# A change to a kernel

A Trainium2 kernel in raw Bass. Each change is traced through the code before it is run; then its result is given, and at the end why.

## The inputs

From the reference program:

~~~python
kernel_name = 'mk_xattn_ffn_d4_seqx_r8_6f6f52'
~~~

The reference program's inputs, by name, type and shape:

~~~text
x: float32 [4, 256, 256]
ctx_2048: float32 [4, 256, 256]
mask_BxSx4224_bf0: bool [4, 256, 528]
L0_xattn_Wq: float32 [256, 256]
L0_xattn_Wk: float32 [64, 256]
L0_xattn_Wv: float32 [64, 256]
L0_xattn_Wfc: float32 [256, 256]
L0_xattn_bfc: float32 [256]
L0_ffn_gate_w: float32 [256, 8]
L0_ffn_w1: float32 [8, 256, 128]
L0_ffn_b1: float32 [8, 128]
L0_ffn_w2: float32 [8, 128, 256]
L0_ffn_b2: float32 [8, 256]
L0_ffn_shared_w1: float32 [256, 256]
L0_ffn_shared_b1: float32 [256]
L0_ffn_shared_w2: float32 [256, 256]
L0_ffn_shared_b2: float32 [256]
L1_xattn_wq: float32 [256, 256]
L1_xattn_wk: float32 [256, 256]
L1_xattn_wv: float32 [256, 256]
L1_xattn_wo: float32 [256, 256]
L1_ffn_w1: float32 [1024, 256]
L1_ffn_w2: float32 [256, 1024]
L2_xattn_Wq: float32 [256, 256]
L2_xattn_Wk: float32 [256, 256]
L2_xattn_Wv: float32 [256, 256]
L2_ffn_W_fc: float32 [1024, 256]
L2_ffn_W_proj: float32 [256, 1024]
L3_xattn_Wq: float32 [256, 256]
L3_xattn_bq: float32 [256]
L3_xattn_Wkv: float32 [256, 512]
L3_xattn_bkv: float32 [512]
L3_xattn_Wp: float32 [256, 256]
L3_xattn_bp: float32 [256]
L3_ffn_router_w: float32 [256, 8]
L3_ffn_w1: float32 [8, 256, 1024]
L3_ffn_w2: float32 [8, 512, 256]
L3_ffn_w_gate: float32 [256, 1024]
L3_ffn_w_up: float32 [256, 1024]
L3_ffn_w_down: float32 [1024, 256]
~~~

## The kernel

This version passes the check below. Parts that the changes do not touch are left out, as marked.

~~~python
from contextlib import ExitStack
import numpy as np
import concourse.bass as bass
from concourse import mybir
F32 = mybir.dt.float32
BF16 = mybir.dt.bfloat16
U8, U16 = mybir.dt.uint8, mybir.dt.uint16
U32 = mybir.dt.uint32
I32 = mybir.dt.int32
ACT = mybir.ActivationFunctionType
ALU = mybir.AluOpType
AX = mybir.AxisListType
P = 128
BATCH, SEQ, D = 4, 256, 256
TOK = BATCH * SEQ
NT = TOK // P
NC = D // P
HALF = TOK // 2
# ... lines 19 to 21 left out
class Core:
    def __init__(self, nc, ctx):
        self.nc, self.ctx, self.serial, self.used, self.old = nc, ctx, 0, [], []
        self.X = self.sb(ctx, "X", [P, NT, D], F32)
        self.XN = self.sb(ctx, "XN", [P, NT, D], F32)
        self.XT = self.sb(ctx, "XT", [P, NC, TOK], F32)
        self.W2E = self.sb(ctx, "W2E", [P, 8, 4 * D], F32)
        both = self.W2E[:, :, :].rearrange("p e n -> p (e n)")
# ... lines 30 to 37 left out
        self.PS = ctx.enter_context(nc.psum_tensor("PS", [P, 8, 512], F32))
# ... lines 39 to 42 left out
    def sb(self, ctx, name, shape, dt):
        self.serial += 1
        return ctx.enter_context(self.nc.sbuf_tensor(f"sb_{name}_{self.serial}", shape, dt))
    def sem(self, name):
        self.serial += 1
        handle = self.nc.alloc_semaphore(f"{name}_{self.serial}")
        self.used.append(handle)
        return handle
# ... lines 51 to 60 left out
    def bank(self, b):
        return self.PS[:, b, :]
# ... lines 63 to 66 left out
        self.eng, self.sem, self.n = eng, sem, 0
# ... lines 68 to 112 left out
def layer_norm(core, weights, ahead=None, ahead_features=None, at_once=False):
# ... lines 114 to 120 left out
    with ExitStack() as ctx:
# ... lines 122 to 127 left out
        with nc.Block() as block:
# ... lines 129 to 162 left out
            def _(act):
                for half in range(2):
                    T = slice(HN * half, HN * half + HN)
# ... lines 166 to 176 left out
            def _(dve):
                for half in range(2):
                    T = slice(HN * half, HN * half + HN)
# ... lines 180 to 194 left out
def out_project(core, Wo, bias_dram):
# ... lines 196 to 198 left out
    with ExitStack() as ctx:
        BB = core.sb(ctx, "bias_all", [P, D], F32)
        with nc.Block() as block:
# ... lines 202 to 224 left out
            def _(act):
                act.preload_act_table_set("sqrt_and_others")
                for half in range(2):
                    act.wait_ge(transposed, 2 * half + 1)
                    act.activation(core.XT[:, 0, half * HALF:(half + 1) * HALF], core.bank(2 * half),
                                   ACT.Copy).then_inc(evacuated, 1)
            @block.vector
            def _(dve):
                for half in range(2):
                    dve.wait_ge(transposed, 2 * half + 2)
                    dve.tensor_copy(core.XT[:, 1, half * HALF:(half + 1) * HALF],
                                    core.bank(2 * half + 1)).then_inc(start, 1)
                dve.wait_ge(loaded, 16)
                for t in range(NT):
                    dve.tensor_tensor(core.X[:, t, :], core.X[:, t, :], BB[:, :], ALU.add).then_inc(biased, 1)
                for u in range(NT // 2):
                    dve.wait_ge(projected, u + 1)
                    dve.wait_ge(biased, 2 * u + 2)
                    dve.tensor_tensor(core.X[:, 2 * u:2 * u + 2, :],
                                      core.PS[:, 4 + u, :].rearrange("p (t d) -> p t d", d=D),
                                      core.X[:, 2 * u:2 * u + 2, :], ALU.add).then_inc(added, 1)
# ... lines 246 to 252 left out
def attention_l0(core, Wq, Wk, Wv, VE, q8, k8, ones_dram, scale, prefetch):
# ... lines 254 to 257 left out
    units = [("k", 0, KD, th) for th in range(2)] + [("q", c, P, th) for c in range(NC) for th in range(2)]
    NU = len(units)
# ... lines 260 to 263 left out
    shared = []
# ... lines 265 to 290 left out
    with ExitStack() as ctx:
# ... lines 292 to 307 left out
        with nc.Block() as block:
# ... lines 309 to 362 left out
            def _(pe):
                def wait_shared(event):
                    n = place_of[event]
                    if n >= 3:
                        kind, i = shared[n - 3]
                        pe.wait_ge({"max": maxed, "turn_max": max_out, "turn": normed}[kind], i + 1)
# ... lines 369 to 474 left out
            def _(act):
                def copy_max(n):
# ... lines 477 to 480 left out
                    act.activation(MT[:, h, :], core.bank_bf16(shared_bank(("turn_max", n)))[0:PARTS * PER, 0:HALF],
                                   ACT.Copy).then_inc(max_out, 1)
                def take_sum(s):
# ... lines 484 to 487 left out
                    act.activation(OS[:, g % 2, b * SEQ:(b + 1) * SEQ], core.PS[:, 4, 0:SEQ],
                                   ACT.Copy).then_inc(summed, 1)
                for n in range(NU + 1):
                    if n < NU:
                        m = units[n][2]
                        act.wait_ge(projected, n + 1)
                        act.activation(part(n, 0), core.PS[0:m, n, :], ACT.Copy).then_inc(high, 1)
                    if n >= 1:
                        u, m = n - 1, units[n - 1][2]
                        act.wait_ge(rest, u + 1)
                        act.activation(part(u, 1), R[0:m, u, :], ACT.Copy).then_inc(middle, 1)
# ... lines 499 to 513 left out
            def _(dve):
                def find_max(m):
                    g, b, j = m // MAXES, m % MAXES // PER, m % PER
                    dve.wait_ge(max_scored, m + 1)
                    dve.tensor_reduce(NM[:, g, 2 * b:2 * b + 2, j:j + 1],
                                      core.bank(shared_bank(("max", m))).rearrange("p (u k) -> p u k", k=SEQ),
                                      axis=AX.X, op=ALU.max, negate=True).then_inc(maxed, 1)
# ... lines 521 to 551 left out
        ins = pe.matmul(core.bank(bank), Wm[:, c, oc * P:(oc + 1) * P], src[:, c, th * HALF:(th + 1) * HALF],
                        start=(c == 0), stop=(c == NC - 1))
    return ins
def attention_l2(core, Wq, Wv, q8, k8, block_mean, zeros, eps, scale, ffn_weights):
# ... lines 556 to 561 left out
    units = [(name, oc, th) for oc in range(NC) for name in ("k", "q") for th in range(2)]
    NU = len(units)
# ... lines 564 to 572 left out
    (q_projected, v_projected, squared, meaned, logged, inverted, scaled, high, rest, middle,
     low, eps_set, mean_in, padded, cleared, ones, v_out, zeroed, stored_q0, stored_1,
     scored, exped, mixed, summed, turned, divided, normed, x_added) = (core.sem(n) for n in names)
    stored_k0 = [core.sem(f"stored_k0_{i}") for i in range(PARTS)]
    q_in, k_in = ([core.sem(f"{n}{i}") for i in range(RING)] for n in ("q_in", "k_in"))
    with ExitStack() as ctx:
# ... lines 579 to 604 left out
        SC = core.sb(ctx, "group_scale", [P, 32], BF16)
        with nc.Block() as block:
# ... lines 607 to 720 left out
            def _(pool):
# ... lines 722 to 750 left out
                for g in range(GROUPS):
# ... lines 752 to 764 left out
                    for half in range(2):
                        piece = lambda T: T[:, 4 * half:4 * half + 4, PER * R8 * g:PER * R8 * (g + 1)]
                        pool.wait_ge(normed, 2 * g + half + 1)
                        pool.tensor_tensor(piece(core.X), piece(core.X), piece(core.XN), ALU.add).then_inc(x_added, 1)
            @block.scalar
            def _(act):
# ... lines 771 to 779 left out
                for u in range(NU):
# ... lines 781 to 783 left out
                    act.activation(SD[:, u % 2, :], core.bank(mean_bank(u)), ACT.Ln, bias=EP[:, 0:1]).then_inc(logged, 1)
# ... lines 785 to 797 left out
            def _(dve):
                def norm(g):
                    for half in range(2):
                        O = core.bank(6 + half).rearrange("p (t j n) -> p t j n", j=PER, n=32)
# ... lines 802 to 835 left out
                def quantise_weights(i, m):
                    part_of = lambda T, k: T[:, k * QUARTER:(k + 1) * QUARTER]
                    if m < 4:
                        if m == 0:
                            dve.wait_ge(cast, i + 1)
                        dve.tensor_reduce(GS[:, 8 * m:8 * m + 8], by_group(part_of(WB, m)), axis=AX.X, op=ALU.add,
                                          apply_absolute_value=True).then_inc(reduced, 1)
                    elif m == 4:
# ... lines 844 to 846 left out
                        dve.tensor_scalar(SC[:, :], GS[:, :], 1.0 / GROUP, 1e-8, ALU.mult, ALU.max).then_inc(scaled_w, 1)
                    else:
                        k = (m - 5) % 4
                        dve.wait_ge(scaled_w, i + 1)
                        S = SC[:, 8 * k:8 * k + 8].unsqueeze(2).to_broadcast([P, 8, GROUP])
# ... lines 852 to 874 left out
                for t in range(NT):
                    dve.wait_ge(x_added, 2 * (GROUPS - 1) + t // 4 + 1)
                    core.row_stats(dve, t)
def moe_gelu(core, ctx, W1, W2, B1, B2, GW):
    nc = core.nc
    E, EX = 8, 10
    logits, taken, vmax, diff, ex, gated, turned, turned_out, up, acted, down, added, biased, completed = (core.sem(n) for n in (
        "logits", "taken", "vmax", "diff", "ex", "gated", "turned", "turned_out", "up", "acted", "down", "added",
        "biased", "completed"))
    units = [(e, th) for e in range(EX) for th in range(2)]
    NU = len(units)
# ... lines 886 to 891 left out
    G = core.sb(ctx, "gates", [P, NT, EX], F32)
    GT = core.sb(ctx, "gates_T", [EX, TOK], F32)
    H = core.sb(ctx, "hidden", [P, 2, HALF], F32)
    with nc.Block() as block:
        @block.tensor
        def _(pe):
            def go_down(u):
                e, th = units[u]
                pe.wait_ge(acted, u + 1)
                if u == 1:
                    pe.wait_ge(taken, 1)
                if u >= 2:
                    pe.wait_ge(added, 4 * (u - 1))
                for j in range(4):
                    ins = pe.matmul(core.PS[:, 4 + 2 * (u % 2) + j // 2, (j % 2) * D:(j % 2 + 1) * D],
                                    H[:, u % 2, j * P:(j + 1) * P], W2[:, e, :], start=True, stop=True)
                ins.then_inc(down, 1)
# ... lines 909 to 913 left out
            for u, (e, th) in enumerate(units):
                if u >= 4:
                    pe.wait_ge(acted, u - 3)
                for c in range(NC):
                    ins = pe.matmul(core.bank(u % 4), W1[:, c, e * P:(e + 1) * P],
                                    core.XT[:, c, th * HALF:(th + 1) * HALF], start=(c == 0), stop=(c == NC - 1))
                ins.then_inc(up, 1)
                if u >= 1:
                    go_down(u - 1)
            pe.wait_ge(gated, 1)
            pe.wait_ge(acted, NU - 2)
            for t in range(NT):
                ins = pe.transpose(core.PS[0:EX, t // 4, (t % 4) * P:(t % 4 + 1) * P], G[:, t, :], core.identf[:, :])
            ins.then_inc(turned, 1)
            go_down(NU - 1)
# ... lines 929 to 934 left out
        def _(act):
            act.wait_ge(diff, 1)
            act.activation(EG[:, :], DF[:, :], ACT.Exp).then_inc(ex, 1)
            for u, (e, th) in enumerate(units):
                act.wait_ge(up, u + 1)
                if u >= 2:
                    act.wait_ge(down, u - 1)
                act.activation(H[:, u % 2, :], core.bank(u % 4), ACT.Gelu, bias=B1[:, e:e + 1]).then_inc(acted, 1)
            act.wait_ge(turned, 1)
            act.activation(GT[0:EX, :], core.PS[0:EX, 0:2, :].rearrange("p b n -> p (b n)"), ACT.Copy
# ... lines 945 to 947 left out
        def _(dve):
# ... lines 949 to 961 left out
            chain(dve.tensor_scalar(DN[:, :], EG[:, :], 1.0, None, ALU.add))
# ... lines 963 to 965 left out
            for k, g in enumerate((G1, G2)):
# ... lines 967 to 969 left out
            chain(dve.memset(G[:, :, E:EX], 1.0))
            dve.tensor_tensor(G[:, :, 0:E], O[0][:, :, :], O[1][:, :, :], ALU.add).then_inc(gated, 1)
            dve.wait_ge(gated, 1)
            for u, (e, th) in enumerate(units):
                dve.wait_ge(down, u + 1)
                if u >= 2:
                    dve.wait_ge(added, 4 * (u - 1))
                for j in range(4):
                    t = 4 * th + j
                    dve.scalar_tensor_tensor(out=core.X[:, t, :],
                                             in0=core.PS[:, 4 + 2 * (u % 2) + j // 2, (j % 2) * D:(j % 2 + 1) * D],
                                             scalar=G[:, t, e:e + 1], in1=core.X[:, t, :],
                                             op0=ALU.mult, op1=ALU.add).then_inc(added, 1)
            dve.wait_ge(biased, 1)
            dve.wait_ge(added, 4 * NU)
            for b in range(4):
                dve.tensor_tensor(core.X[:, 2 * b:2 * b + 2, :], core.bank(b).rearrange("p (t d) -> p t d", d=D),
                                  core.X[:, 2 * b:2 * b + 2, :], ALU.add).then_inc(completed, 1)
            for t in range(NT):
                dve.wait_ge(completed, t // 2 + 1)
                core.row_stats(dve, t)
def route(core, ctx, GW, slots, bank):
    nc = core.nc
# ... lines 993 to 998 stand in the diff
    L = core.sb(ctx, "logit", [P, NT, E], F32)
    M8 = core.sb(ctx, "top", [P, NT, 8], F32)
    IX = core.sb(ctx, "top_index", [P, NT, 8], U32)
    IF = core.sb(ctx, "top_index_f", [P, NT, 8], F32)
    DF, EX, DN = (core.sb(ctx, n, [P, NT], F32) for n in ("gap", "gap_exp", "denominator"))
    O = [core.sb(ctx, f"onehot{k}", [P, NT, E], F32) for k in range(2)]
    MB = core.sb(ctx, "chosen", [P, NT, E], BF16)
    BEFORE = core.sb(ctx, "before", [P, P], F32)
    BEFORE_B = core.sb(ctx, "before_b", [P, P], BF16)
    ONES = core.sb(ctx, "ones", [P, P], BF16)
    NB = core.sb(ctx, "blocks_of", [P, E], F32)
    END = core.sb(ctx, "end", [P, E], F32)
    START = core.sb(ctx, "start", [P, E], F32)
    AT = core.sb(ctx, "slot_of_choice", [P, NT, E], F32)
    PICK = core.sb(ctx, "picked", [P, NT, E], F32)
    SF = core.sb(ctx, "slot_f", [P, NT], F32)
    BI = core.sb(ctx, "block_i", [P, BLOCKS], I32)
    BF = core.sb(ctx, "block_f", [P, BLOCKS], F32)
    EF = core.sb(ctx, "block_expert_f", [P, BLOCKS], F32)
    def pool_part(pool):
# ... lines 1019 to 1023 left out
        pool.iota(BI[:, :], pattern=[[1, BLOCKS]], base=0, channel_multiplier=0).then_inc(made, 1)
        pool.wait_ge(drawn, 2)
        pool.tensor_copy(BEFORE_B[:, :], BEFORE[:, :]).then_inc(made, 1)
    def pe_logits(pe):
        for t in range(NT):
            for c in range(NC):
                ins = pe.matmul(core.PS[:, bank, t * E:(t + 1) * E], core.XT[:, c, t * P:(t + 1) * P],
                                GW[:, c, :], start=(c == 0), stop=(c == NC - 1))
        ins.then_inc(logits, 1)
    def pe_counts(pe):
        pe.wait_ge(made, 3)
        pe.wait_ge(masked, 1)
        pe.matmul(core.PS[:, bank, 0:NT * E], BEFORE_B[:, :], MB[:, :, :].rearrange("p t e -> p (t e)"),
                  start=True, stop=False)
        for back in range(1, NT):
            pe.matmul(core.PS[:, bank, back * E:NT * E], ONES[:, :],
                      MB[:, 0:NT - back, :].rearrange("p t e -> p (t e)"), start=False, stop=(back == NT - 1))
        for t in range(NT):
            ins = pe.matmul(core.PS[:, bank, NT * E:NT * E + E], ONES[:, :], MB[:, t, :],
                            start=(t == 0), stop=(t == NT - 1))
        ins.then_inc(counted, 1)
    def act_part(act):
        act.wait_ge(diff, 1)
        act.activation(EX[:, :], DF[:, :], ACT.Exp).then_inc(ex, 1)
    chain = Chain(nc.vector, core.sem("dve_chain"))
    def dve_choose(dve):
        dve.wait_ge(logits, 1)
        chain(dve.tensor_copy(L[:, :, :], core.PS[:, bank, 0:NT * E].rearrange("p (t e) -> p t e", e=E)))
# ... lines 1052 to 1063 left out
        dve.tensor_tensor(MB[:, :, :], O[0][:, :, :], O[1][:, :, :], ALU.add).then_inc(masked, 1)
        dve.wait_ge(ex, 1)
        chain(dve.tensor_scalar(DN[:, :], EX[:, :], 1.0, None, ALU.add))
        chain(dve.reciprocal(G[0][:, :], DN[:, :]))
        chain(dve.tensor_tensor(G[1][:, :], EX[:, :], G[0][:, :], ALU.mult))
    def dve_place(dve):
        dve.wait_ge(made, 3)
        chain(dve.tensor_copy(BF[:, :], BI[:, :]))
        dve.wait_ge(counted, 1)
        chain(dve.tensor_scalar(NB[:, :], core.PS[:, bank, NT * E:NT * E + E], (P - 1) / 2.0, 1.0 / P, ALU.add, ALU.mult))
        chain(dve.tensor_scalar(NB[:, :], NB[:, :], MAGIC, MAGIC, ALU.add, ALU.subtract))
        chain(dve.tensor_copy(END[:, :], NB[:, :]))
        for e in range(1, E):
            chain(dve.tensor_tensor(END[:, e:e + 1], END[:, e - 1:e], NB[:, e:e + 1], ALU.add))
        chain(dve.tensor_tensor(START[:, :], END[:, :], NB[:, :], ALU.subtract))
        chain(dve.tensor_scalar(START[:, :], START[:, :], float(P), None, ALU.mult))
        chain(dve.tensor_tensor(AT[:, :, :], core.PS[:, bank, 0:NT * E].rearrange("p (t e) -> p t e", e=E),
                                START[:, :].unsqueeze(1).to_broadcast([P, NT, E]), ALU.add))
# ... lines 1082 to 1098 stand in the diff
    units = ([("shared", 0, k) for k in range(SC)] + [("block", None, b) for b in range(BLOCKS)]
# ... lines 1100 to 1128 stand in the diff
    with nc.Block() as block:
# ... lines 1130 to 1145 stand in the diff
                                            bass.IndirectOffsetOnAxis(ap=SLOT[k][:, t:t + 1], axis=0)
                                            ).then_inc(gathered[t], 16)
        @block.sync
        def _(sp):
            sp.wait_ge(scattered, 16 * 2 * NT)
            for b in range(BLOCKS):
                if b >= XRING:
# ... lines 1153 to 1159 stand in the diff
        def _(pe):
            expert = {}
            def turn_x(b):
                pe.wait_ge(x_in[b % XRING], 16 * (b // XRING + 1))
                if b >= 1:
                    pe.wait_ge(x_out, b)
                for c in range(NC):
                    ins = pe.transpose(core.PS[:, 4, c * P:(c + 1) * P], XB[:, b % XRING, c * P:(c + 1) * P],
                                       core.identf[:, :])
                ins.then_inc(x_turned, 1)
            def go_up(u):
                kind, half, i = units[u]
                if u >= 2:
                    pe.wait_ge(hidden, u - 1)
                if kind == "block":
                    if i == 0:
                        pe.wait_ge(routed, 1)
                    pe.wait_ge(x_out, i + 1)
                    expert[i] = pe.value_load(EB[0:1, i:i + 1], min_val=0, max_val=7)
                for side in range(2):
                    for c in range(NC):
                        if kind == "shared":
                            x = WGU[:, side, c, i * P:(i + 1) * P]
                            w = core.XT[:, c, half * HALF:(half + 1) * HALF]
                        else:
                            x = XBT[:, i % 2, c, :]
                            w = W1[:, bass.ds(expert[i], 1), (c * 2 + side) * HID:(c * 2 + side + 1) * HID
                                   ].rearrange("p e n -> p (e n)")
                        ins = pe.matmul(core.bank(2 * (u % 2) + side), x, w, start=(c == 0), stop=(c == NC - 1))
                ins.then_inc(up, 1)
            def turn_hidden(b):
# ... lines 1191 to 1232 stand in the diff
                    kind, half, i = units[n]
# ... lines 1234 to 1259 stand in the diff
            def merge(t):
                dve.wait_ge(gathered[t], 32)
                for k, Y in enumerate((Y1, Y2)):
                    if k:
# ... lines 1264 to 1292 stand in the diff
    with ExitStack() as ctx:
        QT = core.sb(ctx, "l1_QT", [P, NC, TOK], F32)
        KT = core.sb(ctx, "l1_KT", [P, NC, TOK], F32)
        VN = core.sb(ctx, "l1_VN", [P, NT, D], F32)
        VC = core.sb(ctx, "l1_VC", [P, NT, D], F32)
        OT = core.sb(ctx, "l1_OT", [P, NC, TOK], F32)
        E = core.sb(ctx, "l1_E", [P, 2, 2 * SEQ], F32)
        EN = core.sb(ctx, "l1_EN", [P, 2, 2 * SEQ], F32)
        ET = core.sb(ctx, "l1_ET", [P, 2, 4, P], F32)
        NM = core.sb(ctx, "l1_NM", [P, NT], F32)
        NB = core.sb(ctx, "l1_NB", [P, NT], F32)
        ZS = core.sb(ctx, "l1_ZS", [P, NT], F32)
        RZ = core.sb(ctx, "l1_RZ", [P, NT], F32)
        VF = core.sb(ctx, "l3_vf", [P, NC, TOK], F32)
# ... lines 1307 to 1311 left out
        with nc.Block() as block:
# ... lines 1313 to 1322 left out
            def _(pe):
                n = 0
                for Wm in (Wq, Wk):
                    for oc in range(NC):
                        for th in range(2):
                            if n >= 4:
                                pe.wait_ge(v3_out, (n - 4) // 2 + 1)
                            for c in range(NC):
                                ins = pe.matmul(core.bank(n), Wm[:, c, oc * P:(oc + 1) * P],
                                                core.XT[:, c, th * HALF:(th + 1) * HALF],
# ... lines 1333 to 1343 left out
            def copies():
                n = 0
                for T in (QT, KT):
                    for oc in range(NC):
                        for th in range(2):
                            yield n, T[:, oc, th * HALF:(th + 1) * HALF], core.bank(n)
                            n += 1
                for b in range(4):
                    yield 8 + b, VN[:, 2 * b:2 * b + 2, :], core.bank(b).rearrange("p (t d) -> p t d", d=D)
            @block.scalar
            def _(act):
# ... lines 1355 to 1357 left out
                for n, dst, src in copies():
                    if n % 2 == 0:
                        act.wait_ge(projected, n + 1)
                        act.activation(dst, src, ACT.Copy).then_inc(copied_a, 1)
# ... lines 1362 to 1372 left out
            def _(dve):
                chain = Chain(dve, core.sem("dve_chain"))
                dve.wait_ge(v3_out, NC)
                chain(dve.tensor_reduce(SV, VF[:, :, :], axis=AX.X, op=ALU.max, apply_absolute_value=True))
# ... lines 1377 to 1385 left out
        with nc.Block() as block:
            @block.tensor
            def _(pe):
                def scores(t):
# ... lines 1390 to 1392 left out
                    for half, T in enumerate((core.CT, KT)):
# ... lines 1394 to 1436 left out
            def _(act):
                for t in range(NT + 2):
                    if t < NT:
# ... lines 1440 to 1442 left out
                        act.activation(E[:, t % 2, :], core.bank(t % 2), ACT.Exp, bias=NB[:, t:t + 1], scale=scale,
                                       accum_out=ZS[:, t:t + 1]).then_inc(exped, 1)
                    if 1 <= t < NT + 1:
# ... lines 1446 to 1449 left out
                        act.activation(ET[:, u % 2].rearrange("p k q -> p (k q)"), core.bank(2 + u % 2),
                                       ACT.Copy).then_inc(turned_out, 1)
                act.preload_act_table_set("sqrt_and_others")
            @block.vector
            def _(dve):
# ... lines 1455 to 1459 left out
                def add(u):
                    dve.wait_ge(projected, u + 1)
                    dve.tensor_tensor(core.X[:, u, :], core.PS[:, 6 + u % 2, 0:D], core.X[:, u, :],
                                      ALU.add).then_inc(added, 1)
                for t in range(NT + 3):
                    if t < NT:
                        dve.wait_ge(scored, t + 1)
                        dve.reduce_max(NM[:, t:t + 1], core.bank(t % 2), axis=AX.X).then_inc(maxed, 1)
# ... lines 1468 to 1478 left out
                    if t >= 3:
                        add(t - 3)
# ... lines 1481 to 1485 left out
def ffn_ternary(core, W1, W2, Wk3, bk3, KB3):
    nc = core.nc
    HID = 4 * D
    HC = HID // P
    with ExitStack() as ctx:
# ... lines 1491 to 1502 left out
        H = core.sb(ctx, "h_all", [P, NT, HID], F32)
        G = core.sb(ctx, "g_once", [P, 2, HID], F32)
# ... lines 1505 to 1523 left out
        with nc.Block() as block:
# ... lines 1525 to 1555 left out
            def _(dve):
# ... lines 1557 to 1574 left out
                dve.tensor_scalar(XQ[:, :, :].rearrange("p t d -> p (t d)"), TMP[:, :], -MAGIC, None,
                                  ALU.add).then_inc(ready, 1)
# ... lines 1577 to 1580 left out
        up, once, twice, weights, squared, squared_v, maxed, rooted, rounded, quant, turned, turned_out, down, added = (
            core.sem(n) for n in ("up", "once", "twice", "weights", "squared", "squared_v", "maxed", "rooted",
                                  "rounded", "quant", "turned",
                                  "turned_out", "down", "added"))
        with nc.Block() as block:
            @block.tensor
            def _(pe):
                for t in range(NT):
# ... lines 1589 to 1594 left out
                    ins.then_inc(up, 1)
                for t in range(NT + 1):
# ... lines 1597 to 1604 left out
                    if t >= 1:
# ... lines 1606 to 1614 left out
                        ins.then_inc(down, 1)
            @block.scalar
            def _(act):
                for t in range(NT):
                    act.wait_ge(up, t + 1)
# ... lines 1620 to 1624 left out
                    act.activation(H[:, t, :], G[:, t % 2, :], ACT.Gelu).then_inc(twice, 1)
# ... lines 1626 to 1634 left out
                for t in range(NT):
                    act.wait_ge(turned, t + 1)
                    if t >= 2:
                        act.wait_ge(down, t - 1)
                    act.activation(HQT[:, t % 2].rearrange("p k q -> p (k q)"), core.bank_bf16(4 + t % 2),
                                   ACT.Copy).then_inc(turned_out, 1)
            @block.vector
            def _(dve):
# ... lines 1643 to 1658 left out
                for t in range(NT + 2):
                    if t < NT:
                        dve.tensor_scalar(H[:, t, :], H[:, t, :], st["f2"][:, t:t + 1], MAGIC,
                                          ALU.mult, ALU.add).then_inc(rounded, 1)
# ... lines 1663 to 1665 left out
                        dve.tensor_scalar(HQ[:, t % 2, :], H[:, t, :], -MAGIC, None, ALU.add).then_inc(quant, 1)
                    if t >= 2:
                        u = t - 2
                        dve.wait_ge(down, u + 1)
                        dve.scalar_tensor_tensor(out=core.X[:, u, :], in0=core.PS[:, 6 + u % 2, 0:D],
                                                 scalar=st["deq2"][:, u:u + 1], in1=core.X[:, u, :],
                                                 op0=ALU.mult, op1=ALU.add).then_inc(added, 1)
# ... lines 1673 to 1677 left out
def ffn_relu2(core, W1, W2, KB, k16, experts):
    nc = core.nc
    HID = 4 * D
    HC = HID // P
# ... lines 1682 to 1694 left out
    units = [(th, k) for th in range(2) for k in range(HC)]
    NU = len(units)
    down_bank = lambda t: core.PS[:, 3 + t // 2, (t % 2) * D:(t % 2 + 1) * D] if t < 4 else core.PS[
        :, (2, 5, 6, 7)[t - 4], 0:D]
    with ExitStack() as ctx:
        R = core.sb(ctx, "relu", [P, 2, HALF], F32)
        H = core.sb(ctx, "h", [P, 2, HC, HALF], F32)
# ... lines 1702 to 1711 left out
        pair = lambda T, b: T[:, 2 * b:2 * b + 2, :]
# ... lines 1713 to 1715 left out
        with nc.Block() as block:
# ... lines 1717 to 1741 left out
            def _(pe):
                def go_up(n):
# ... lines 1744 to 1749 left out
                    ins.then_inc(up, 1)
                def go_down(t, k):
                    return pe.matmul(down_bank(t).rearrange("p (c n) -> p c n", c=NC),
                                     H[:, t // 4, k, (t % 4) * P:(t % 4 + 1) * P], down_weights[:, :, k, :],
                                     start=(k == 0), stop=(k == HC - 1))
                def mean(th):
                    pe.wait_ge(pooled, HC * (th + 1))
# ... lines 1757 to 1762 left out
                pe.wait_ge(squared, HC)
                for j in range(4):
                    for k in range(HC):
                        ins = go_down(j, k)
                    ins.then_inc(down, 1)
# ... lines 1768 to 1773 left out
                for k in range(HC):
                    pe.wait_ge(squared, HC + k + 1)
                    for t in range(4, 8):
                        ins = go_down(t, k)
                        if k == HC - 1:
                            ins.then_inc(down, 1)
# ... lines 1780 to 1783 left out
            def _(pool):
                pool.memset(ONE[:, :], 1.0).then_inc(one_made, 1)
                for n, (th, k) in enumerate(units):
# ... lines 1787 to 1789 left out
                    else:
                        pool.wait_ge(pooled, n)
                        pool.tensor_tensor(SUM[:, th, :], SUM[:, th, :], S4[:, n % 2, :], ALU.add).then_inc(pooled, 1)
            @block.scalar
            def _(act):
                def root(th):
                    T = slice(4 * th, 4 * th + 4)
                    act.wait_ge(eps_added, th + 1)
                    act.activation(RS[:, T], MS[:, T], ACT.Sqrt).then_inc(rooted, 1)
                for n in range(NU + 1):
                    if n < NU:
                        act.wait_ge(up, n + 1)
                        if n >= 2:
                            act.wait_ge(squared, n - 1)
                        act.activation(R[:, n % 2, :], core.bank(n % 2), ACT.Relu).then_inc(relued, 1)
                    if n >= 1:
# ... lines 1806 to 1810 left out
                        act.activation(S4[:, u % 2, :], H[:, th, k, :], ACT.Square).then_inc(quart, 1)
                    for b in range(NT // 2):
                        if n == 12:
                            act.wait_ge(k_back, b + 1)
                            act.activation(pair(KP[:, 0], b), pair(KB, b), ACT.Copy).then_inc(k_high, 1)
                        if n == 13:
                            act.wait_ge(k_rest, b + 1)
                            act.activation(pair(KP[:, 1], b), pair(KR, b), ACT.Copy).then_inc(k_middle, 1)
# ... lines 1819 to 1821 left out
            def _(dve):
# ... lines 1823 to 1852 left out
                for n, (th, k) in enumerate(units):
                    dve.wait_ge(relued, n + 1)
                    dve.tensor_tensor(H[:, th, k, :], R[:, n % 2, :], R[:, n % 2, :], ALU.mult).then_inc(squared, 1)
                    key_step(n)
                for th in range(2):
                    T = slice(4 * th, 4 * th + 4)
# ... lines 1859 to 1864 left out
                    for t in range(4 * th, 4 * th + 4):
                        dve.wait_ge(down, t + 1)
                        dve.scalar_tensor_tensor(out=core.X[:, t, :], in0=down_bank(t), scalar=RS[:, t:t + 1],
                                                 in1=core.X[:, t, :], op0=ALU.mult, op1=ALU.add).then_inc(added, 1)
# ... lines 1869 to 1873 left out
def attention_l3(core, Wq, bq, ks, VI, SQS, experts, all_experts, spare):
# ... lines 1875 to 1882 left out
    units = [(h, t) for h in range(HEADS) for t in range(NT)]
    NU = len(units)
# ... lines 1885 to 1892 left out
    with ExitStack() as ctx:
# ... lines 1894 to 1906 left out
        S = lambda u: core.PS[:, 2 * (u % SRING):2 * (u % SRING) + 2, :].rearrange("p b n -> p (b n)")
# ... lines 1908 to 1917 left out
        with nc.Block() as block:
# ... lines 1919 to 2003 left out
            def _(act):
                for half in range(2):
                    act.wait_ge(q_turned, 2 * half + 1)
                    act.activation(QT[:, 0, half * HALF:(half + 1) * HALF], core.bank_bf16(4 + 2 * half)[:, 0:HALF],
                                   ACT.Copy).then_inc(out_a, 1)
# ... lines 2009 to 2017 left out
            def _(dve):
                for half in range(2):
                    dve.wait_ge(projected, half + 1)
                    dve.tensor_tensor(half_of(QF, half), core.PS[:, 2 * half:2 * half + 2, :].rearrange(
                        "p b (u d) -> p (b u) d", d=D), bq.unsqueeze(1).to_broadcast([P, 4, D]), ALU.add).then_inc(q_copied, 1)
# ... lines 2023 to 2041 left out
                for n in range(NU + LAG + 1):
                    if n < NU:
                        dve.wait_ge(scored, n + 1)
                        dve.tensor_reduce(NM[:, n:n + 1], S(n), axis=AX.X, op=ALU.max, negate=True).then_inc(maxed, 1)
                        h, t = units[n]
                        dve.wait_ge(maxed, n + 1)
                        dve.tensor_scalar(NB[:, n:n + 1], NM[:, n:n + 1], scale_of(h, t), LN255,
                                          ALU.mult, ALU.add).then_inc(biased, 1)
# ... lines 2050 to 2062 left out
def layers_kernel(nc, dram, scratch, out):
    with ExitStack() as ctx:
        core = Core(nc, ctx)
        slot = [0]
        def place(specs):
            W = core.W[slot[0] % 2]
            slot[0] += 1
            at, views, loads = 0, {}, []
# ... lines 2071 to 2090 left out
        layer_norm(core, loads, at_once=True)
# ... lines 2092 to 2126 left out
        layer_norm(core, loads, ahead_features=Wv3)
# ... lines 2128 to 2138 left out
        layer_norm(core, loads, ahead_features=w["L2WkT"])
# ... lines 2140 to 2157 left out
        WD = core.sb(ctx, "L3wd", [P, 8, D], F32)
        WGU = core.W[0][:, 0:4 * TOK].rearrange("p (s c n) -> p s c n", s=2, c=NC)
        shared = [(router[:, :, :], dram["L3router"].rearrange("(c p) n -> p c n", p=P)),
# ... lines 2161 to 2178 left out
def kernel(**inputs):
# ... lines 2180 to 2210 left out
    dram = {k: nc.dram_tensor(k, v.shape, mybir.dt.from_np(v.dtype), kind="ExternalInput").ap()
# ... lines 2212 to 2221 left out
~~~

## The check

Each version is built for the chip and then run in the instruction-level simulator with its race detector on. The run must end, and the outputs must be finite and agree with the reference within bounds. A version can fail by a data race, a semaphore race, a deadlock, NaN or inf, wrong values, a read of memory that it has not written, or a refusal by the build. The simulator fills memory that was never written with NaN and refuses most reads of bytes that still belong to an earlier tile.

## Change 1, to the kernel above

~~~diff
--- before.py
+++ after.py
@@ -993,6 +993,7 @@
     E, BLOCKS = 8, slots // P
     logits, vmax, diff, ex, masked, counted, drawn, made, routed = (core.sem(n) for n in (
         "logits", "vmax", "diff", "ex", "masked", "counted", "drawn", "made", "routed"))
+    placed = core.sem("placed")
     G = [core.sb(ctx, f"gate{k}", [P, NT], F32) for k in range(2)]
     SLOT = [core.sb(ctx, f"slot{k}", [P, NT], U32) for k in range(2)]
     EB = core.sb(ctx, "block_expert", [P, BLOCKS], I32)
@@ -1082,17 +1083,18 @@
         for k in range(2):
             chain(dve.tensor_tensor(PICK[:, :, :], AT[:, :, :], O[k][:, :, :], ALU.mult))
             chain(dve.tensor_reduce(SF[:, :], PICK[:, :, :], axis=AX.X, op=ALU.add))
-            chain(dve.tensor_copy(SLOT[k][:, :], SF[:, :]))
+            dve.tensor_copy(SLOT[k][:, :], SF[:, :]).then_inc(placed, 1)
+            dve.wait_ge(placed, k + 1)
         chain(dve.tensor_scalar(EF[:, :], BF[:, :], END[:, 0:1], None, ALU.is_ge))
         for e in range(1, E - 1):
             chain(dve.scalar_tensor_tensor(out=EF[:, :], in0=BF[:, :], scalar=END[:, e:e + 1], in1=EF[:, :],
                                            op0=ALU.is_ge, op1=ALU.add))
         dve.tensor_copy(EB[:, :], EF[:, :]).then_inc(routed, 1)
-    return G, SLOT, EB, routed, pe_logits, pe_counts, act_part, dve_choose, dve_place, pool_part
+    return G, SLOT, EB, placed, routed, pe_logits, pe_counts, act_part, dve_choose, dve_place, pool_part
 def moe_silu(core, ctx, W1, WGU, WD, GW, xs, ys, out):
     nc = core.nc
     HID, HC = 512, 4
-    G, SLOT, EB, routed, pe_logits, pe_counts, act_route, dve_choose, dve_place, pool_route = route(
+    G, SLOT, EB, placed, routed, pe_logits, pe_counts, act_route, dve_choose, dve_place, pool_route = route(
         core, ctx, GW, xs.shape[0], 4)
     BLOCKS = EB.shape[1]
     SC = 2 * HC
@@ -1100,29 +1102,24 @@
              + [("shared", 1, k) for k in range(SC)])
     NU = len(units)
     block_unit = lambda b: SC + b
-    downs_at = [[] for n in range(NU + 2)]
-    for b in range(BLOCKS):
-        downs_at[block_unit(b) + 2].append(("block", b))
-    for t in range(4):
-        downs_at[SC - 1].append(("shared", t))
-        downs_at[NU + 1].append(("shared", 4 + t))
-    downs = [d for at in downs_at for d in at]
-    down_count = {d: i + 1 for i, d in enumerate(downs)}
+    shared_index = lambda n: n if n < SC else n - BLOCKS
+    SHARED_BANKS = ((6, 7), (6, 4))
     XRING, YRING = 4, 3
     XB = core.sb(ctx, "block_x", [P, XRING, D], F32)
     XBT = core.sb(ctx, "block_xT", [P, 2, NC, P], F32)
     H = core.sb(ctx, "hidden", [P, 2, HID], F32)
     HT = core.sb(ctx, "hidden_T", [P, 2, HC, P], F32)
-    HS = core.sb(ctx, "shared_hidden_T", [P, SC, HALF], F32)
+    HS = core.sb(ctx, "shared_hidden_T", [P, 2, HALF], F32)
     YB = core.sb(ctx, "block_y", [P, YRING, D], F32)
     def hidden_of(n):
         kind, half, i = units[n]
-        return HS[:, i, :] if kind == "shared" else H[:, i % 2, :]
+        return HS[:, i % 2, :] if kind == "shared" else H[:, i % 2, :]
     Y1 = core.XN
     Y2 = W1[:, 0, :].rearrange("p (t d) -> p t d", d=D)
-    (scattered, x_turned, x_out, up, silued, hidden, h_turned, h_out, down, y_out, merged) = (
+    (scattered, x_turned, x_out, up, silued, hidden, h_turned, h_out, down, y_out, merged, shared_down,
+     x_added) = (
         core.sem(n) for n in ("scattered", "x_turned", "x_out", "up", "silued", "hidden", "h_turned", "h_out",
-                              "down", "y_out", "merged"))
+                              "down", "y_out", "merged", "shared_down", "x_added"))
     x_in = [core.sem(f"x_in{i}") for i in range(XRING)]
     y_stored = [core.sem(f"y_stored{i}") for i in range(YRING)]
     gathered = [core.sem(f"gathered{t}") for t in range(NT)]
@@ -1130,16 +1127,16 @@
         @block.gpsimd
         def _(pool):
             pool_route(pool)
-            pool.wait_ge(routed, 1)
             pool.wait_ge(core.xs_cleared, 16)
-            for t in range(NT):
-                for k in range(2):
+            for k in range(2):
+                pool.wait_ge(placed, k + 1)
+                for t in range(NT):
                     pool.indirect_dma_start(xs, bass.IndirectOffsetOnAxis(ap=SLOT[k][:, t:t + 1], axis=0),
                                             core.XN[:, t, :], None).then_inc(scattered, 16)
             pool.wait_ge(scattered, 16 * 2 * NT)
             for r in range(YRING):
                 pool.wait_ge(y_stored[r], 16 * ((BLOCKS - 1 - r) // YRING + 1))
-            pool.wait_ge(down, down_count[("block", BLOCKS - 1)])
+            pool.wait_ge(down, BLOCKS)
             for t in range(NT):
                 for k, Y in enumerate((Y1, Y2)):
                     pool.indirect_dma_start(Y[:, t, :], None, ys,
@@ -1153,7 +1150,10 @@
                     sp.wait_ge(x_turned, b - XRING + 1)
                 sp.dma_start(XB[:, b % XRING, :], xs[b * P:(b + 1) * P, :]).then_inc(x_in[b % XRING], 16)
             for t in range(NT):
-                sp.wait_ge(merged, 2 * (t + 1))
+                if t < NT // 2:
+                    sp.wait_ge(merged, 2 * (t + 1))
+                else:
+                    sp.wait_ge(x_added, NT // 2 + 1 + t - NT // 2)
                 sp.dma_start(out[t * P:(t + 1) * P, :], core.X[:, t, :]).then_inc(core.out_stored, 16)
             sp.wait_ge(core.out_stored, 16 * NT)
         @block.tensor
@@ -1191,42 +1191,58 @@
                 pe.wait_ge(hidden, block_unit(b) + 1)
                 if b >= 2:
                     pe.wait_ge(h_out, b - 1)
+                if b == 1:
+                    pe.wait_ge(x_added, NT // 2)
                 for k in range(HC):
                     ins = pe.transpose(core.PS[:, 5 + b % 2, k * P:(k + 1) * P], H[:, b % 2, k * P:(k + 1) * P],
                                        core.identf[:, :])
                 ins.then_inc(h_turned, 1)
-            def go_down(kind, i):
-                if down_count[(kind, i)] >= 2:
-                    pe.wait_ge(y_out, down_count[(kind, i)] - 1)
-                if kind == "shared":
-                    pe.wait_ge(hidden, SC if i < 4 else NU)
-                    for k in range(SC):
-                        ins = pe.matmul(core.PS[:, 7, 0:D], HS[:, k, (i % 4) * P:(i % 4 + 1) * P], WD[:, k, :],
-                                        start=(k == 0), stop=(k == SC - 1))
+            def go_down(b):
+                if b == 0:
+                    pe.wait_ge(x_added, NT // 2)
                 else:
-                    pe.wait_ge(h_out, i + 1)
-                    for k in range(HC):
-                        w = core.W2E[:, bass.ds(expert[i], 1), k * D:(k + 1) * D].rearrange("p e n -> p (e n)")
-                        ins = pe.matmul(core.PS[:, 7, 0:D], HT[:, i % 2, k, :], w, start=(k == 0), stop=(k == HC - 1))
+                    pe.wait_ge(y_out, b)
+                pe.wait_ge(h_out, b + 1)
+                for k in range(HC):
+                    w = core.W2E[:, bass.ds(expert[b], 1), k * D:(k + 1) * D].rearrange("p e n -> p (e n)")
+                    ins = pe.matmul(core.PS[:, 7, 0:D], HT[:, b % 2, k, :], w, start=(k == 0), stop=(k == HC - 1))
                 ins.then_inc(down, 1)
+            def shared_part(n):
+                kind, half, k = units[n]
+                pe.wait_ge(hidden, n + 1)
+                if half and k == 0:
+                    pe.wait_ge(h_out, BLOCKS)
+                    pe.wait_ge(x_out, BLOCKS)
+                for t in range(4):
+                    ins = pe.matmul(core.PS[:, SHARED_BANKS[half][t // 2], t % 2 * D:(t % 2 + 1) * D],
+                                    HS[:, k % 2, t * P:(t + 1) * P], WD[:, k, :], start=(k == 0 and t % 2 == 0), stop=(k == SC - 1 and t % 2 == 1))
+                    ins.then_inc(shared_down, 1)
             pe_logits(pe)
-            for n in range(NU + 2):
+            for n in range(NU + 1):
                 if n < NU:
                     go_up(n)
                 if n == 1:
                     pe_counts(pe)
-                if 1 <= n <= NU and units[n - 1][0] == "block":
+                if n >= 1 and units[n - 1][0] == "shared" and n != SC:
+                    shared_part(n - 1)
+                if n == SC - 1:
+                    shared_part(n)
+                    turn_x(0)
+                    turn_x(1)
+                if n >= 1 and units[n - 1][0] == "block":
                     turn_hidden(units[n - 1][2])
-                for d in downs_at[n]:
-                    if d[0] == "shared":
-                        go_down(*d)
-                if n + 1 < NU and units[n + 1][0] == "block":
-                    turn_x(units[n + 1][2])
-                for d in downs_at[n]:
-                    if d[0] == "block":
-                        go_down(*d)
+                if n < NU and units[n][0] == "block" and units[n][2] + 2 < BLOCKS:
+                    turn_x(units[n][2] + 2)
+                if 2 <= n and units[n - 2][0] == "block":
+                    go_down(units[n - 2][2])
         @block.scalar
         def _(act):
+            def copy_x(b):
+                act.wait_ge(x_turned, b + 1)
+                if b >= 2:
+                    act.wait_ge(up, block_unit(b - 2) + 1)
+                act.activation(XBT[:, b % 2].rearrange("p c n -> p (c n)"), core.PS[:, 4, 0:D], ACT.Copy
+                               ).then_inc(x_out, 1)
             act_route(act)
             for n in range(NU + 1):
                 if n < NU:
@@ -1234,26 +1250,24 @@
                     act.wait_ge(up, n + 1)
                     if kind == "block" and i >= 2:
                         act.wait_ge(h_turned, i - 1)
-                    if kind == "shared" and half:
-                        act.wait_ge(down, down_count[("shared", 3)])
+                    if kind == "shared" and shared_index(n) >= 2:
+                        act.wait_ge(shared_down, 4 * (shared_index(n) - 1))
                     act.activation(hidden_of(n), core.bank(2 * (n % 2)), ACT.Silu).then_inc(silued, 1)
-                if n + 1 < NU and units[n + 1][0] == "block":
-                    b = units[n + 1][2]
-                    act.wait_ge(x_turned, b + 1)
-                    if b >= 2:
-                        act.wait_ge(up, block_unit(b - 2) + 1)
-                    act.activation(XBT[:, b % 2].rearrange("p c n -> p (c n)"), core.PS[:, 4, 0:D], ACT.Copy
-                                   ).then_inc(x_out, 1)
+                if n == SC - 1:
+                    for b in range(2):
+                        copy_x(b)
+                if n < NU and units[n][0] == "block" and units[n][2] + 2 < BLOCKS:
+                    copy_x(units[n][2] + 2)
                 if n >= 1 and units[n - 1][0] == "block":
                     b = units[n - 1][2]
                     act.wait_ge(h_turned, b + 1)
                     if b >= 2:
-                        act.wait_ge(down, down_count[("block", b - 2)])
+                        act.wait_ge(down, b - 1)
                     act.activation(HT[:, b % 2].rearrange("p k n -> p (k n)"), core.bank(5 + b % 2), ACT.Copy
                                    ).then_inc(h_out, 1)
                 if n >= 3 and units[n - 3][0] == "block":
                     b = units[n - 3][2]
-                    act.wait_ge(y_out, down_count[("block", b)])
+                    act.wait_ge(y_out, b + 1)
                     act.dma_start(ys[b * P:(b + 1) * P, :], YB[:, b % YRING, :]).then_inc(y_stored[b % YRING], 16)
         @block.vector
         def _(dve):
@@ -1264,29 +1278,38 @@
                         dve.wait_ge(merged, 2 * t + 1)
                     dve.scalar_tensor_tensor(out=core.X[:, t, :], in0=Y[:, t, :], scalar=G[k][:, t:t + 1],
                                              in1=core.X[:, t, :], op0=ALU.mult, op1=ALU.add).then_inc(merged, 1)
+            def add_shared(half, t):
+                dve.wait_ge(shared_down, 4 * SC * (half + 1) - 3 + t)
+                X = core.X[:, 4 * half + t, :]
+                if half:
+                    dve.wait_ge(merged, 2 * NT)
+                dve.tensor_tensor(X, X, core.PS[:, SHARED_BANKS[half][t // 2], t % 2 * D:(t % 2 + 1) * D], ALU.add
+                                  ).then_inc(x_added, 1)
             dve_choose(dve)
-            for n in range(NU + 2):
-                if n < NU:
-                    dve.wait_ge(silued, n + 1)
-                    dve.tensor_tensor(hidden_of(n), hidden_of(n), core.bank(2 * (n % 2) + 1), ALU.mult
-                                      ).then_inc(hidden, 1)
+            for n in range(NU):
+                dve.wait_ge(silued, n + 1)
+                dve.tensor_tensor(hidden_of(n), hidden_of(n), core.bank(2 * (n % 2) + 1), ALU.mult
+                                  ).then_inc(hidden, 1)
                 if n == 1:
                     dve_place(dve)
-                for kind, i in downs_at[n]:
-                    dve.wait_ge(down, down_count[(kind, i)])
-                    if kind == "block":
-                        if i >= YRING:
-                            dve.wait_ge(y_stored[i % YRING], 16 * (i // YRING))
-                        dve.tensor_copy(YB[:, i % YRING, :], core.PS[:, 7, 0:D]).then_inc(y_out, 1)
-                    else:
-                        dve.tensor_tensor(core.X[:, i, :], core.X[:, i, :], core.PS[:, 7, 0:D], ALU.add
-                                          ).then_inc(y_out, 1)
-                        dve.wait_ge(y_out, down_count[(kind, i)])
-                        if i >= 4:
-                            merge(i)
-                if n == NU - SC + 7:
+                if n == SC - 1:
+                    for t in range(4):
+                        add_shared(0, t)
+                if n >= 2 and units[n - 2][0] == "block":
+                    b = units[n - 2][2]
+                    dve.wait_ge(down, b + 1)
+                    if b >= YRING:
+                        dve.wait_ge(y_stored[b % YRING], 16 * (b // YRING))
+                    dve.tensor_copy(YB[:, b % YRING, :], core.PS[:, 7, 0:D]).then_inc(y_out, 1)
+                if n == NU - 2:
+                    dve.wait_ge(x_added, NT // 2)
                     for t in range(4):
                         merge(t)
+                if n == NU - 1:
+                    for t in range(4, NT):
+                        merge(t)
+            for t in range(4):
+                add_shared(1, t)
 def attention_l1(core, dram, Wq, Wk, Wv, Wo, xs, bv3, VI, SV):
     nc = core.nc
     scale = 1.0 / np.sqrt(D).item()
~~~

### Trace

1. The diff, hunk by hunk.
 - `route`: new semaphore `placed`. The `SLOT[k]` copies leave the chain and increment `placed`, and DVE then waits `k + 1`.
 - `moe_silu` setup: `downs_at` is removed, `SHARED_BANKS = ((6, 7), (6, 4))` is added, `HS` shrinks from SC to 2 slots, and `shared_down` and `x_added` are new.
 - Pool: scatters are k-outer behind `placed`; the gather waits `down >= BLOCKS`.
 - SP: the last four stores wait on `x_added`.
 - PE: `go_down` handles only blocks in bank 7. `shared_part` accumulates four token tiles, two per bank. `turn_x` runs two blocks ahead.
 - ACT: `copy_x` is moved ahead, and HS reuse waits on `shared_down`.
 - DVE: `add_shared` is new and the merges are regrouped.

2. `placed`. Could a scatter read SLOT before it is written? Pool does `pool.wait_ge(placed, k + 1)` before the scatters of that k. DVE completes the `SLOT[0]` copy at 1 and the `SLOT[1]` copy at 2. PICK and SF of k=1 are rewritten only after `dve.wait_ge(placed, 1)`. Pool does not use EB; PE still waits `routed` at block 0. The chain's body is left out, but its operations before the copy are unchanged. This closes.

3. Let B = BLOCKS. Units are n=0..7 shared half 0, n=8..7+B blocks, and n=8+B..15+B shared half 1.
 HS reuse: `act.wait_ge(shared_down, 4 * (shared_index(n) - 1))`. At n=2 it waits 4, which is part 0 done, the last reader of HS[0]. At n=7 it waits 24, part 5 done. At n=8+B the index is 8 and the wait is 28, part 6 done, the last reader of HS[0]. This closes with exact counts.

4. PE order around the start of the blocks. At n=7: go_up(7), shared_part(6), shared_part(7) (waits hidden 8), turn_x(0), turn_x(1).
 - turn_x(1) waits x_out 1, which ACT supplies from copy_x(0) after silu(7).
 - silu(7) needs up 8 and shared_down 24, both issued earlier.
 - x_in needs the scatters, hence `placed` from DVE at n=1, which needs `counted` from PE at n=1.

 There is no cycle. Bank 4 was last read by `dve_place` before `placed`, so turn_x(0) comes after it through scattered and x_in.

5. Middle trips.
 - PE n=8: go_up waits x_out 1, then turn_x(2) waits x_out 2.
 - ACT n=8: copy_x(2) waits x_turned 3 and up 9, so XBT[0] has been consumed.
 - PE n=9: turn_hidden(0) to bank 5.
 - PE n=10: turn_hidden(1) to bank 6 after `x_added >= 4`; go_down(0) to bank 7 after `x_added >= 4` and h_out 1.
 - DVE n=10: down 1 gives y_out 1.
 - ACT n=11: stores after y_out 1.
 - PE n=11: go_down(1) waits y_out 1.

 HT reuse at b=2 waits down 1, so that closes too.

6. The end. At PE n=9+B, shared_part(8+B) waits h_out B and x_out B, so banks 6 and 4 have been read out. go_down(B-1) then follows in bank 7, which half 1 does not use. DVE at n=9+B evacuates block B-1, and ACT at n=10+B stores it. Pool waits y_stored and down B, then gathers.
 DVE reaches merge(0) at n=14+B. By then the stores need nothing further from DVE, so there is no deadlock. Y2's overwrite of W1 comes after down B, behind every block go_up on PE.

7. X ordering. merge(0..3) runs after `x_added >= 4`. add_shared(1, t) waits merged 16. SP waits merged 2, 4, 6, 8 and then x_added 5, 6, 7, 8. These counts match the add order.

8. Accumulation bits. Bank 6, k=0: t=0 has start and clears the bank; t=1 has no start, finds its bits clear and overwrites. Later k add on both halves. Does a second start wipe a neighbour? Only `k == 0 and t % 2 == 0` starts, and nothing else writes bank 6 or 7 during half 0. In half 1, go_down(B-1) starts only bank 7. The sums are right; the Trainium skill's page on PSUM allows exactly this use of one first matmul per bank.

9. Now the reads of those banks. Does `dve.wait_ge(shared_down, 4 * SC * (half + 1) - 3 + t)` hold until the bank is quiet? Each matmul increments by one, since `ins.then_inc(shared_down, 1)` stands inside the t loop. Half 0:
 - t=0 waits 29. Part 7 contributes 29 (t=0, bank 6 columns 0:256), 30 (t=1, bank 6 columns 256:512), 31 (t=2, bank 7 columns 0:256) and 32 (t=3, bank 7 columns 256:512).
 - So add_shared(0,0) may read bank 6 as soon as t=0's matmul completes. PE goes straight on with t=1 into the same bank 6, all 128 partitions.
 - PE has no wait between the two, and DVE's threshold 29 does not include increment 30.

 Could another wait order them? DVE's preceding instruction is the multiply that raises hidden to 8, which is earlier than all of part 7. Nothing does.

10. add_shared(0,2) repeats it: it waits 31 and reads bank 7 while t=3 (increment 32) writes bank 7. The columns differ, so the values are separate. But the Trainium skill's page on PSUM states that a TensorE write and a VectorE read of one bank and quadrant collide whichever columns they touch, and that it must be guarded by bank.
 The overlap is near certain in time, because PE's next matmul is already queued when DVE is released.

11. Half 1, t=0 waits 61 and reads bank 6 while increment 62 writes it; t=2 waits 63 on bank 4. The `merged >= 16` wait usually delays DVE past the matmuls, but it does not depend on PE's part 15+B, so this pair is unordered as well.

12. Operand legality: add_shared has one PSUM input and SBUF X. HS, WD and the output slice are [P,128], [P,256] and [P,256] in fp32. HS shrinks, so space falls.

13. Weighing. Semaphore counts, slot reuse and progress all close. The one fault is the per-tile release of a bank shared by two tiles: DVE reads bank 6 after increment 29 while the matmul of increment 30 writes bank 6. It is met at n=7, before any output. The forecast is a PSUM bank conflict, a data race; the remaining doubt is whether disjoint columns in one bank are reported.

Verdict before the run: it fails with a data race (chance of passing: 27 in 100).

### Result

The version failed with a data race.

~~~text
PsumBankConflict: PSUM bank conflict (core 0): DVE READ(PS) and the earlier PE WRITE(PS) both use PSUM bank 6, partitions 0-31, and nothing orders them: the earlier instruction is PE instruction #3655 and engine DVE is only synchronized with PE instructions through #3654.
Prior Instruction I-10569 :  PE Matmult out=[dt.float32@PS_set+3328:[[4096, 128], [1, 256]]] in=[dt.float32@sb_L3wd_393_set+1792:[[2048, 128], [1, 256]], dt.float32@sb_shared_hidden_T_496_set+640:[[1024, 128], [1, 128]]] start_tensor_calc=False stop_tensor_calc=True tile_size=(128, 128) tile_position=(0, 0)  update:S[shared_down_509]++1
Current Instruction I-12879 : DVE TensorTensor wait:S[shared_down_509]>=29 out=[dt.float32@sb_X_1_set:[[2048, 128], [1, 256]]] in=[dt.float32@sb_X_1_set:[[2048, 128], [1, 256]], dt.float32@PS_set+3072:[[4096, 128], [1, 256]]] op=AluOpType.add  update:S[x_added_510]++1
~~~

## Trying a fix

Steps 9 to 11 found this: the DVE add waits shared_down>=29 and reads PS bank 6 while PE instruction #3655, increment 30, writes it. Each add must wait for both tiles of its bank: 30 and 32, then 62 and 64; the one threshold line serves every case.

~~~diff
--- before.py
+++ after.py
@@ -1280,5 +1280,5 @@
                                              in1=core.X[:, t, :], op0=ALU.mult, op1=ALU.add).then_inc(merged, 1)
             def add_shared(half, t):
-                dve.wait_ge(shared_down, 4 * SC * (half + 1) - 3 + t)
+                dve.wait_ge(shared_down, 4 * SC * (half + 1) - 2 + 2 * (t // 2))
                 X = core.X[:, 4 * half + t, :]
                 if half:
~~~

The waits become 30, 30, 32, 32 and 62, 62, 64, 64. Matmuls complete in PE order, so the bank an add reads has had its last write. Later writes to banks 6 and 7 wait for x_added 4. PE reaches 32 and 64 without needing these adds, so no cycle arises and no count is exceeded. The remaining risk is a second fault hidden behind this early one, such as the accumulation flags of the tile pairs or something in left-out lines. Chance of passing: 87 in 100.

The patched version passed the check.

The pass confirms that thresholds 30, 32, 62 and 64 order each add behind the last matmul of its bank, and that no further fault stops the check; the patched version was not run on a chip. It cures the fault. One sentence of the try is too broad: on its way to 64, PE does need the four adds of half 0, through `pe.wait_ge(x_added, NT // 2)`. Those adds wait for at most 32, which PE reaches without any add, so there is still no cycle. The only overlap given up is the forbidden one, between the first tile's add and the second tile's last matmul. `shared_part` could instead increment once per bank, with ACT's and DVE's counts recomputed.

## Why change 1 failed

The deciding rule is the Trainium skill's page on PSUM: accesses by two engines must be ordered by bank and quadrant, not by address.

Before the change each result had bank 7 alone, and `go_down` held the next one behind `y_out`.

A chip would be harmed if the accesses coincide, and nothing prevents that, as PE runs straight on: that page reports an error status and wrong read data (this kernel not run on a chip).

The trace in hindsight. Steps 9 and 10 decided it: the first found the unordered pair, the second gave the rule that disjoint columns do not help.

The result settles step 13's doubt: disjoint columns of one bank are reported. Step 10's "near certain in time" rests on a guess about timing; the message shows only missing order. The further pairs of steps 10 and 11 were not reported, since the check stopped at the first; the patched version orders them too, though no run tested them alone. Step 2 rested partly on the left-out chain body.

To carry over. When a change packs several matmul outputs into one PSUM bank and counts each matmul on a semaphore, check every matmul that writes the bank in the quadrants being read, not just those of the columns read. Each must be ordered before the read, as by a threshold that covers it, or after the read, as by a wait on PE for the reader.
